# A change to a kernel

A Trainium2 kernel in Tile. Each change is traced through the code before it is run; then its result is given, and at the end why.

## The reference

~~~python
import numpy as np
import jax
import jax.numpy as jnp
def _softmax(x, axis=-1):
    return jax.nn.softmax(x, axis=axis)
def _gelu(x):
    return jax.nn.gelu(x, approximate=True)
def _silu(x):
    return jax.nn.silu(x)
def _sigmoid(x):
    return jax.nn.sigmoid(x)
def _layernorm(x, axis=-1, eps=1e-05):
    m = jnp.mean(x, axis=axis, keepdims=True)
    v = jnp.var(x, axis=axis, keepdims=True)
    return (x - m) / jnp.sqrt(v + eps)
def _scatter_add(tgt, idx, src, axis=0):
    return tgt.at[idx].add(src)
def _segment_sum(src, seg, n):
    return jax.ops.segment_sum(src, seg, n)
kernel_name = 'mk_prb_d1_jaxref_r8_bfec6f'
def setup_inputs(seed: int=0):
    np.random.seed(seed)
    _w = jnp.asarray
    def _L0_attn_setup():
        import jax, jax.numpy as jnp
        import numpy as np
        HEAD_NUM = 16
        NEG_BIG = 1000000.0
        key = jax.random.key(seed)
        ks = jax.random.split(key, 5)
        E = 128
        B, S = (1, 512)
        x = jax.random.normal(ks[0], (B, S, E), dtype=jnp.float32)
        W1 = jax.random.normal(ks[1], (E, 3 * E), dtype=jnp.float32) * (1.0 / np.sqrt(E))
        b1 = jax.random.normal(ks[2], (3 * E,), dtype=jnp.float32) * 0.02
        Wp = jax.random.normal(ks[3], (E, E), dtype=jnp.float32) * (1.0 / np.sqrt(E))
        bp = jax.random.normal(ks[4], (E,), dtype=jnp.float32) * 0.02
        return {'x': x, 'W1': W1, 'b1': b1, 'Wp': Wp, 'bp': bp}
    _L0_attn_in = _L0_attn_setup()
    def _L0_ffn_setup():
        import jax, jax.numpy as jnp
        import numpy as np
        TOP_K = 2
        def _ffn(x, gw, uw, dw):
            return jax.nn.silu(x @ gw.T) * (x @ uw.T) @ dw.T
        key = jax.random.key(seed)
        ks = jax.random.split(key, 8)
        w = lambda k, shape: jax.random.normal(k, shape, jnp.float32) * 0.02
        return dict(x=jax.random.normal(ks[0], (4, 256, 128), jnp.float32), gate_w=w(ks[1], (8, 128)), expert_gate=w(ks[2], (8, 352, 128)), expert_up=w(ks[3], (8, 352, 128)), expert_down=w(ks[4], (8, 128, 352)), shared_gate=w(ks[5], (352, 128)), shared_up=w(ks[6], (352, 128)), shared_down=w(ks[7], (128, 352)))
    _L0_ffn_in = _L0_ffn_setup()
    _d = {'L0_attn_x': _L0_attn_in['x'], 'L0_attn_W1': _L0_attn_in['W1'], 'L0_attn_b1': _L0_attn_in['b1'], 'L0_attn_Wp': _L0_attn_in['Wp'], 'L0_attn_bp': _L0_attn_in['bp'], 'L0_ffn_gate_w': _L0_ffn_in['gate_w'], 'L0_ffn_expert_gate': _L0_ffn_in['expert_gate'], 'L0_ffn_expert_up': _L0_ffn_in['expert_up'], 'L0_ffn_expert_down': _L0_ffn_in['expert_down'], 'L0_ffn_shared_gate': _L0_ffn_in['shared_gate'], 'L0_ffn_shared_up': _L0_ffn_in['shared_up'], 'L0_ffn_shared_down': _L0_ffn_in['shared_down']}
    _x0 = _d['L0_attn_x']
    _d['L0_attn_x'] = jax.random.normal(jax.random.fold_in(jax.random.key(seed), 1), (8, 512, 128), dtype=_x0.dtype)
    del _x0
    return _d
def reference(L0_attn_x, L0_attn_W1, L0_attn_b1, L0_attn_Wp, L0_attn_bp, L0_ffn_gate_w, L0_ffn_expert_gate, L0_ffn_expert_up, L0_ffn_expert_down, L0_ffn_shared_gate, L0_ffn_shared_up, L0_ffn_shared_down):
    def _L0_attn_ref(x, W1, b1, Wp, bp):
        import jax, jax.numpy as jnp
        import numpy as np
        HEAD_NUM = 16
        NEG_BIG = 1000000.0
        B, S, E = x.shape
        H = HEAD_NUM
        d = E // H
        dk = jnp.asarray(d, x.dtype) ** 0.5
        h = x @ W1 + b1
        h = jnp.swapaxes(h.reshape(B, S, H, 3 * d), 1, 2)
        q, k, v = (h[..., :d], h[..., d:2 * d], h[..., 2 * d:])
        w = jnp.einsum('bhqd,bhkd->bhqk', q, k) / dk
        mask = jnp.tril(jnp.ones((S, S), dtype=x.dtype))
        w = jax.nn.softmax(w * mask - (1.0 - mask) * NEG_BIG, axis=-1)
        a = jnp.einsum('bhqk,bhkd->bhqd', w, v)
        a = jnp.swapaxes(a, 1, 2).reshape(B, S, E)
        return a @ Wp + bp
    def _L0_ffn_ref(x, gate_w, expert_gate, expert_up, expert_down, shared_gate, shared_up, shared_down):
        import jax, jax.numpy as jnp
        import numpy as np
        TOP_K = 2
        def _ffn(x, gw, uw, dw):
            return jax.nn.silu(x @ gw.T) * (x @ uw.T) @ dw.T
        B, S, H = x.shape
        xf = x.reshape(-1, H)
        T = xf.shape[0]
        E = expert_gate.shape[0]
        shared = _ffn(xf, shared_gate, shared_up, shared_down)
        logits = xf @ gate_w.T
        probs = jax.nn.softmax(logits, axis=-1)
        topw, topi = jax.lax.top_k(probs, TOP_K)
        topw = topw / (topw.sum(-1, keepdims=True) + 1e-20)
        comb = jnp.zeros((T, E), xf.dtype).at[jnp.arange(T)[:, None], topi].add(topw)
        def body(acc, ws):
            gw, uw, dw, wcol = ws
            return (acc + _ffn(xf, gw, uw, dw) * wcol[:, None], None)
        routed, _ = jax.lax.scan(body, jnp.zeros_like(xf), (expert_gate, expert_up, expert_down, comb.T))
        return (shared + routed).reshape(B, S, H)
    x = L0_attn_x
    xn = _layernorm(x, axis=-1)
    x = x + _L0_attn_ref(xn, L0_attn_W1, L0_attn_b1, L0_attn_Wp, L0_attn_bp) + _L0_ffn_ref(xn, L0_ffn_gate_w, L0_ffn_expert_gate, L0_ffn_expert_up, L0_ffn_expert_down, L0_ffn_shared_gate, L0_ffn_shared_up, L0_ffn_shared_down)
    return x
_drawn_inputs = setup_inputs
def setup_inputs(seed=0):
    import zlib
    import numpy as np
    out = dict(_drawn_inputs(seed))
    spreads = {}
    factors = {'L0_attn_b1': 17.328,
     'L0_attn_bp': 15.961,
     'L0_ffn_gate_w': 8.0,
     'L0_ffn_expert_gate': 8.0,
     'L0_ffn_expert_up': 8.0,
     'L0_ffn_expert_down': 8.0,
     'L0_ffn_shared_gate': 5.959,
     'L0_ffn_shared_up': 5.908,
     'L0_ffn_shared_down': 5.937}
    for name, (base, spread) in spreads.items():
        noise = np.random.default_rng([zlib.crc32(name.encode()), seed]).standard_normal(out[name].shape)
        drawn = base * np.exp(spread * noise) if base else spread * noise
        out[name] = jnp.asarray(drawn.astype(out[name].dtype))
    for name, factor in factors.items():
        out[name] = (out[name] * factor).astype(out[name].dtype)
    return out
~~~

## The kernel

This version passes the check below. Lines that stand in the diff are not repeated here, as marked.

~~~python
import struct
from contextlib import ExitStack
from functools import partial
import concourse.bass as bass
import concourse.tile as tile
from concourse import mybir
from concourse.bass import ds, ts
from concourse.masks import make_identity
from concourse._compat import with_exitstack
F32 = mybir.dt.float32
I32 = mybir.dt.int32
BF16 = mybir.dt.bfloat16
AF = mybir.ActivationFunctionType
ALU = mybir.AluOpType
AX = mybir.AxisListType
PSUM = bass.MemoryType.PSUM
PE = mybir.EngineType.PE
DRAM = bass.MemoryType.DRAM
SYNC = mybir.DependencyInfo(mybir.DependencyClass.Sync, mybir.DependencyReason.DATA)
P = 128
B, S, E = 8, 512, 128
H, D = 16, 8
NC = S // P
NT = B * NC
NG = H // 4
HH = H // 2
# ... lines 27 to 42 stand in the diff
QK = 9 * D
@with_exitstack
def attn_moe_kernel(
    ctx: ExitStack,
    tc: tile.TileContext,
    x: bass.AP,
    w1q: bass.AP,
    w1k: bass.AP,
    bq: bass.AP,
    bk: bass.AP,
    w1v: bass.AP,
    bv: bass.AP,
    wp: bass.AP,
    bp: bass.AP,
    gate_w: bass.AP,
    w_exp: bass.AP,
    out: bass.AP,
):
    nc = tc.nc
    const = ctx.enter_context(tc.tile_pool(name="const", bufs=1))
    eps_sb = const.tile([P, 1], F32, name="eps_sb")
    nc.vector.memset(eps_sb, EPS)
    x_sb = const.tile([P, NT, E], F32, name="x_sb")
    w1q_sb = const.tile([E, P], F32, name="w1q_sb")
    w1k_sb = const.tile([E, P], F32, name="w1k_sb")
    bq_sb = const.tile([P, 1], F32, name="bq_sb")
    bk_sb = const.tile([P, 1], F32, name="bk_sb")
    w1v_sb = const.tile([E, H * D], F32, name="w1v_sb")
    bv_sb = const.tile([P, H, D], F32, name="bv_sb")
    gate_sb = const.tile([E, NE], F32, name="gate_sb")
    ws_sb = const.tile([P, 3 * FP], F32, name="ws_sb")
    wp_sb = const.tile([E, E], F32, name="wp_sb")
    bp_sb = const.tile([P, E], F32, name="bp_sb")
    def load_x(b):
        nc.sync.dma_start(x_sb[:, ts(b, NC), :], x[b].rearrange("(c p) e -> p c e", p=P))
    root = const.tile([P, 1], F32, name="root")
    nc.scalar.activation(root, eps_sb, AF.Sqrt)
    load_x(0)
    nc.sync.dma_start(w1q_sb, w1q)
    nc.sync.dma_start(w1k_sb, w1k)
    nc.scalar.dma_start(gate_sb, gate_w)
    nc.scalar.dma_start(bq_sb, bq)
    nc.scalar.dma_start(bk_sb, bk)
    nc.scalar.dma_start(w1v_sb, w1v)
    load_x(1)
    nc.sync.dma_start(bv_sb.rearrange("p h d -> p (h d)"), bv.to_broadcast([P, H * D]))
    for b in range(2, B):
        load_x(b)
    nc.sync.dma_start(ws_sb, w_exp[NE])
    ident = const.tile([P, P], F32, name="ident")
    make_identity(nc, ident)
    v_ext = []
    for i in range(NV):
        t = const.tile([P, NC, H, 32], F32, name=f"v_ext{i}")
        v_ext.append(t)
    qs, ks = [], []
    for i in range(NU):
        q = const.tile([P, HH, S], BF16, name=f"qs{i}")
        k = const.tile([P, HH, S], BF16, name=f"ks{i}")
        qs.append(q)
        ks.append(k)
    nc.gpsimd.memset(ks[0][64:96].rearrange("p h s -> p (h s)").bitcast(F32), PAIR_OF_ONES)
    for t in v_ext:
        nc.gpsimd.memset(t, 0.0)
        nc.gpsimd.memset(t[:, :, :, D : D + 1], 1.0)
    mask_q = const.tile([P, P], BF16, name="mask_q")
    mask_k = const.tile([P, P], BF16, name="mask_k")
    for m, sign in ((mask_q, 1), (mask_k, -1)):
        nc.gpsimd.memset(m, 0.0)
        nc.gpsimd.affine_select(
            out=m, in_=m, pattern=[[-sign, P]], compare_op=ALU.is_ge, fill=MASKED,
            base=0, channel_multiplier=sign,
        )
    ident16 = const.tile([P, P], BF16, name="ident16")
    nc.scalar.copy(ident16, ident)
    ones16 = const.tile([P, P], BF16, name="ones16")
    nc.gpsimd.memset(ones16, 1.0)
    before = const.tile([P, P], BF16, name="before")
    nc.gpsimd.affine_select(
        out=before, in_=ones16, pattern=[[1, P]], compare_op=ALU.is_gt, fill=0.0,
        base=0, channel_multiplier=-1,
    )
    count_i = const.tile([P, NB], I32, name="count_i")
    nc.gpsimd.iota(count_i, pattern=[[1, NB]], base=0, channel_multiplier=0)
    rank = const.tile([P, NE], F32, name="rank")
    for e in range(NE):
        nc.vector.memset(rank[:, e : e + 1], float(NE - e))
    upto = const.tile([P, NE, NE], F32, name="upto")
    nc.gpsimd.memset(upto, 1.0)
    nc.gpsimd.affine_select(
        out=upto, in_=upto, pattern=[[1, NE], [-1, NE]], compare_op=ALU.is_ge, fill=0.0,
        base=0, channel_multiplier=0,
    )
    xnT = const.tile([E, NT * P], F32, name="xnT")
    rows_attT = const.tile([P, NT * P], F32, name="rows_attT")
    rows = rows_attT.rearrange("p (t e) -> p t e", e=E)
    attT = rows_attT
    weight = const.tile([P, TOPK, NT], F32, name="weight")
    slot = const.tile([P, TOPK, NT], I32, name="slot")
    expert = const.tile([P, NB], I32, name="expert")
    dram1 = ctx.enter_context(tc.tile_pool(name="dram1", bufs=1, space=DRAM))
    slots = dram1.tile([NB * BLK, E], F32, name="slots")
    results = dram1.tile([NB * BLK, E], F32, name="results")
    def pool(name, bufs, **kw):
        return ctx.enter_context(tc.tile_pool(name=name, bufs=bufs, **kw))
    dram = pool("scratch", 2, space=DRAM)
    qk = pool("qk", 1)
    at = pool("at", 2)
    pr = pool("prob", 4)
    hid = pool("hid", 2)
    res = pool("res", 3)
    w_ps = pool("w_ps", 1, space=PSUM)
    m_ps = pool("m_ps", 1, space=PSUM)
    av_ps = pool("av_ps", 1, space=PSUM)
    gu_ps = pool("gu_ps", 1, space=PSUM)
    mi_ps = pool("mi_ps", 2, space=PSUM)
    def misc(shape, name, dtype=F32):
        return mi_ps.tile(shape, dtype, tag="mi", name=name)
    a_sb, in_dram, parts_of = {}, {}, {}
    def project_qk(b, i):
        if i == 0:
            p_new = qk.tile([P, 2, 3, S], BF16, name="parts")
            r_new = qk.tile([P, 2, S], F32, name="rest")
            parts_of[b] = p_new, r_new
        parts, rest = parts_of[b]
# ... lines 168 to 174 stand in the diff
        nc.scalar.copy(parts[:, i, 1, :], rest[:, i, :])
        nc.vector.tensor_tensor(parts[:, i, 2, :], rest[:, i, :], parts[:, i, 1, :], ALU.subtract)
        if i == 0:
            dq = dram.tile([3, D * H, S], BF16, name="dq")
            nc.sync.dma_start(dq.rearrange("p m s -> m p s"), parts[:, 0])
            in_dram[b] = (dq.rearrange("p (d h) s -> (p d) h s", h=H),)
        else:
            dk = dram.tile([5, D * H, S], BF16, name="dk")
# ... lines 183 to 188 stand in the diff
            nc.tensor.matmul(
                ps[:, c].rearrange("p h d -> p (h d)"),
                lhsT=xnT[:, ts(b * NC + c, P)], rhs=w1v_sb, start=True, stop=True,
            )
        nc.vector.tensor_tensor(
            v_ext[b % NV][:, :, :, :D], ps,
            bv_sb.unsqueeze(1).to_broadcast([P, NC, H, D]), ALU.add,
        )
    def fetch(u):
        b, half = divmod(u, 2)
        heads = ds(half * HH, HH)
        rows_q, rows_k = in_dram[b]
# ... lines 201 to 207 stand in the diff
        if queries:
            lhsT, rhs = q[:QK, ts(i, P)], k[:QK, : (i + 1) * P]
        else:
            lhsT, rhs = k[: QK + 3, ts(i, P)], q[: QK + 3, i * P :]
        nc.tensor.matmul(out_, lhsT=lhsT, rhs=rhs, start=True, stop=False)
    def masked(out_, m):
        nc.tensor.matmul(out_, lhsT=ident16, rhs=m, start=False, stop=True)
    TILES = [("wide", 0), ("wide", 2), ("mixed", 0), ("mixed", 2), ("half", 0)]
    NTILES = len(TILES)
    def fill(n, kind, j, queries):
        ps = (m_ps if queries else w_ps).tile([P, 2, S], F32, name="sc" if queries else "scT")
        m = mask_q if queries else mask_k
        by_width = {(i + 1) * P if queries else S - i * P: i for i in range(NC)}
        def diagonal(w):
            return w - P if queries else 0
        for t in range(2):
            if kind == "half":
                for u in range(2):
                    scores(ps[:, t, ts(u, 2 * P)], n, 2 * t + u, by_width[2 * P], queries)
                    at_ = u * 2 * P + diagonal(2 * P)
                    masked(ps[:, t, at_ : at_ + P], m)
                continue
            at_ = 0
            for w in (S,) if kind == "wide" else (3 * P, P):
                scores(ps[:, t, at_ : at_ + w], n, j + t, by_width[w], queries)
                d = at_ + diagonal(w)
                masked(ps[:, t, d : d + P], m)
                at_ += w
        return ps
    row_max = {}
    def maxima(n, kind, j):
        ps = fill(n, kind, j, True)
        if (kind, j) == TILES[0]:
            m_new = at.tile([P, 4, NC], F32, name="row_max")
            row_max[n] = m_new
        m = row_max[n]
        if kind == "wide":
            found = [(ps, m[:, j : j + 2, 3])]
        elif kind == "mixed":
            found = [
                (ps[:, :, : 3 * P], m[:, j : j + 2, 2]),
                (ps[:, :, 3 * P :], m[:, j : j + 2, 0]),
            ]
# ... lines 251 to 257 stand in the diff
        rest = at.tile([P, 16], F32, name="m_rest")
        nc.vector.scalar_tensor_tensor(parts[:, 0], m, -2.0, m, ALU.mult, ALU.add)
        nc.vector.scalar_tensor_tensor(rest, m, -1.0, parts[:, 0], ALU.mult, ALU.subtract)
        nc.vector.scalar_tensor_tensor(parts[:, 1], rest, 2.0, rest, ALU.mult, ALU.subtract)
        nc.vector.tensor_tensor(parts[:, 2], rest, parts[:, 1], ALU.subtract)
        return parts
    def shift(n, parts):
        ps = misc([48, P], "mT_ps", BF16)
        nc.tensor.transpose(ps, parts.rearrange("p r m -> p (r m)"), ident16)
        mT = at.tile([48, P], BF16, name="mT")
        nc.vector.tensor_copy(mT, ps)
        for r in range(3):
            nc.sync.dma_start(
                qs[n // 2 % NU][QK + r : QK + r + 1, ts(n % 2, 4), :].rearrange(
                    "o h (c s) -> o (h c) s", s=P
                ),
                mT[ts(r, 16)],
            )
    def weigh(n, kind, j):
        ps = fill(n, kind, j, False)
        pT = pr.tile([P, 2, S], F32, name="pT")
        nc.scalar.activation(pT, ps, AF.Exp, scale=D**-0.5)
        return pT
    def attend(n, tiles, av):
        b, g = divmod(n, NG)
        def add(jj, c, weights):
            nc.tensor.matmul(
                av[32 * jj : 32 * jj + 32, c * P :], lhsT=v_ext[b % NV][:, c, 4 * g + jj, :],
                rhs=weights, start=(c == 0), stop=(c == NC - 1), skip_group_check=True,
            )
        heads = [(j + t, pT[:, t]) for _, j, pT in reversed(tiles) for t in range(2)]
        kind = tiles[0][0]
        if kind == "wide":
            for jj, w in heads:
                add(jj, 0, w)
        elif kind == "mixed":
            for jj, w in heads:
                add(jj, 1, w[:, : 3 * P])
            for jj, w in heads:
                add(jj, 3, w[:, 3 * P :])
        else:
            for t, w in heads:
                for u in range(2):
                    add(2 * t + u, 2, w[:, ts(u, 2 * P)])
    group_sums = {}
    def evacuate(n, av):
        o_sb = at.tile([P, S], F32, name="o_sb")
        nc.scalar.copy(o_sb, av)
        group_sums[n] = o_sb
    def divide(n):
        b, g = divmod(n, NG)
        o_sb = group_sums.pop(n)
        ot = misc([P, NC, 4, 32], "ot")
        for c in range(NC):
            nc.tensor.transpose(ot[:, c].rearrange("p j s -> p (j s)"), o_sb[:, ts(c, P)], ident)
        rden = at.tile([P, NC, 4, 1], F32, name="rden")
        nc.vector.reciprocal(rden, ot[:, :, :, D : D + 1])
        if g == 0:
            a_new = at.tile([P, NC, E], F32, name="a_new")
            a_sb[b] = a_new
        nc.vector.tensor_tensor(
            a_sb[b][:, :, ts(g, 4 * D)].rearrange("p c (j d) -> p c j d", d=D),
            ot[:, :, :, :D], rden.to_broadcast([P, NC, 4, D]), ALU.mult,
        )
    def turn(b):
        ps = misc([E, S], "aT_ps")
        for c in range(NC):
            nc.tensor.transpose(ps[:, ts(c, P)], a_sb[b][:, c, :], ident)
        nc.scalar.copy(attT[:, ts(b, S)], ps)
    def offset(b):
        xb = x_sb[:, ts(b, NC), :]
        nc.gpsimd.tensor_tensor(xb, xb, bp_sb.unsqueeze(1).to_broadcast([P, NC, E]), ALU.add)
    def join(b):
        ps = misc([P, NC, E], "p_ps")
        for c in range(NC):
            nc.tensor.matmul(
                ps[:, c], lhsT=attT[:, ts(b * NC + c, P)], rhs=wp_sb, start=True, stop=True
            )
# ... lines 336 to 385 stand in the diff
        h = hidden.pop(k)
        y = misc([P, MB, E], "y")
# ... lines 388 to 414 stand in the diff
            slots, bass.IndirectOffsetOnAxis(ap=slot[:, i, t : t + 1], axis=0), rows[:, t, :], None,
        )
        if sent:
            tc.declare_no_dep(d.ins, group="sends", reason="no two pairs share a slot")
        tc.add_to_no_dep_group("sends", d.ins)
        sent.append(d.ins)
    got = {}
    def collect(t, i):
        r = later_pools["got"].tile([P, E], F32, name="r")
        nc.gpsimd.indirect_dma_start(
            r, None, results, bass.IndirectOffsetOnAxis(ap=slot[:, i, t : t + 1], axis=0)
# ... lines 426 to 477 stand in the diff
                nc.tensor.matmul(
# ... lines 479 to 500 stand in the diff
            return v.unsqueeze(2).to_broadcast([P, NT, NE])
        rank_b = rank.unsqueeze(1).to_broadcast([P, NT, NE])
        lmax = ro.tile([P, NT], F32, name="lmax")
        nc.vector.tensor_reduce(lmax, logits, AX.X, ALU.max)
        left = logits
        hots, tops = [], [lmax]
        for i in range(TOPK):
            if i:
                rest = ro.tile([P, NT, NE], F32, name="rest")
                nc.vector.scalar_tensor_tensor(rest, hots[0], MASKED, logits, ALU.mult, ALU.add)
                left = rest
                top = ro.tile([P, NT], F32, name=f"top{i}")
                nc.vector.tensor_reduce(top, left, AX.X, ALU.max)
                tops.append(top)
            cand = ro.tile([P, NT, NE], F32, name=f"cand{i}")
            nc.vector.tensor_tensor(cand, left, spread(tops[i]), ALU.is_equal)
            nc.vector.tensor_tensor(cand, cand, rank_b, ALU.mult)
            first = ro.tile([P, NT], F32, name=f"first{i}")
            nc.vector.tensor_reduce(first, cand, AX.X, ALU.max)
            hot = ro.tile([P, NT, NE], F32, name=f"hot{i}")
            nc.vector.tensor_tensor(hot, cand, spread(first), ALU.is_equal)
            hots.append(hot)
        both = ro.tile([P, NT, NE], BF16, name="both")
# ... lines 524 to 529 stand in the diff
            nc.tensor.matmul(
                place[:, t + 1 :], lhsT=ones16,
                rhs=both[:, t : t + 1].to_broadcast([P, NT - 1 - t, NE]),
                start=False, stop=False, skip_group_check=True,
            )
        nc.tensor.matmul(place, lhsT=before, rhs=both, start=False, stop=True)
        mine = ro.tile([P, NE], F32, name="mine")
        nc.vector.tensor_reduce(mine, both.rearrange("p t e -> p e t"), AX.X, ALU.add)
        mine16 = ro.tile([P, NE], BF16, name="mine16")
        nc.vector.tensor_copy(mine16, mine)
        total_ps = misc([P, NE], "total_ps")
        nc.tensor.matmul(total_ps, lhsT=ones16, rhs=mine16, start=True, stop=True)
        total = ro.tile([P, NE], F32, name="total")
        nc.vector.tensor_copy(total, total_ps)
        most = NT * P // BLK
        full_at = ro.tile([P, most], F32, name="full_at")
        nc.vector.tensor_scalar_mul(full_at, count[:, :most], float(BLK))
        over = ro.tile([P, NE, most], F32, name="over")
        nc.vector.tensor_tensor(
            over, total.unsqueeze(2).to_broadcast([P, NE, most]),
            full_at.unsqueeze(1).to_broadcast([P, NE, most]), ALU.is_gt,
        )
        blocks = ro.tile([P, NE], F32, name="blocks")
        nc.vector.tensor_reduce(blocks, over, AX.X, ALU.add)
        sums = ro.tile([P, NE, NE], F32, name="sums")
        nc.vector.tensor_tensor(
            sums, upto, blocks.unsqueeze(1).to_broadcast([P, NE, NE]), ALU.mult
        )
        ends = ro.tile([P, NE], F32, name="ends")
        nc.vector.tensor_reduce(ends, sums, AX.X, ALU.add)
        starts = ro.tile([P, NE], F32, name="starts")
        nc.vector.tensor_tensor(starts, ends, blocks, ALU.subtract)
        nc.vector.tensor_scalar_mul(starts, starts, float(BLK))
        where = ro.tile([P, NT, NE], F32, name="where")
        nc.vector.tensor_tensor(
            where, place, starts.unsqueeze(1).to_broadcast([P, NT, NE]), ALU.add
        )
        for i in range(TOPK):
            own = ro.tile([P, NT, NE], F32, name=f"own{i}")
            nc.vector.tensor_tensor(own, where, hots[i], ALU.mult)
            own_sum = ro.tile([P, NT], F32, name=f"own_sum{i}")
            nc.vector.tensor_reduce(own_sum, own, AX.X, ALU.add)
            nc.vector.tensor_copy(slot[:, i], own_sum)
        done = ro.tile([P, NB, NE], F32, name="done")
        nc.vector.tensor_tensor(
            done, count.unsqueeze(2).to_broadcast([P, NB, NE]),
            ends.unsqueeze(1).to_broadcast([P, NB, NE]), ALU.is_ge,
        )
        which = ro.tile([P, NB], F32, name="which")
        nc.vector.tensor_reduce(which, done, AX.X, ALU.add)
        nc.vector.tensor_scalar_min(expert, which, float(NE - 1))
        prob = ro.tile([P, NT, NE], F32, name="prob")
        nc.vector.tensor_tensor(prob, logits, spread(lmax), ALU.subtract)
        nc.scalar.activation(prob, prob, AF.Exp)
        psum = ro.tile([P, NT], F32, name="psum")
        nc.vector.tensor_reduce(psum, prob, AX.X, ALU.add)
        nc.vector.reciprocal(psum, psum)
        chosen = []
        for i in range(TOPK):
            p_ = ro.tile([P, NT], F32, name=f"p{i}")
            nc.vector.tensor_tensor(p_, tops[i], lmax, ALU.subtract)
            nc.scalar.activation(p_, p_, AF.Exp)
            nc.vector.tensor_tensor(p_, p_, psum, ALU.mult)
            chosen.append(p_)
        wsum = ro.tile([P, NT], F32, name="wsum")
        nc.vector.tensor_tensor(wsum, chosen[0], chosen[1], ALU.add)
        nc.vector.tensor_scalar_add(wsum, wsum, 1e-20)
        nc.vector.reciprocal(wsum, wsum)
        for i in range(TOPK):
# ... lines 599 to 639 stand in the diff
        if g == 0 and b + 1 < B:
            due(5 * n + 3, partial(project_qk, b + 1, 0))
            due(5 * n + 4, partial(project_qk, b + 1, 1))
            due(5 * n + 5, partial(project_v, b + 1))
        if g == 2:
            due(5 * n + 2, partial(offset, b))
        for i, (kind, j) in enumerate(TILES):
            step = n * NTILES + i
# ... lines 648 to 655 stand in the diff
            late = []
            if i == 1:
                av = av_ps.tile([P, S], F32, name="av")
            if i in (1, 3, 4):
# ... lines 660 to 670 stand in the diff
            due(step + 3, partial(turn, b))
            due(step + 4, partial(join, b))
    for f in late:
        f()
    while aside or beside is not None:
        do, more = next(beside, (None, []))
        if do is None and not more and not aside:
            break
        if do is not None:
            do()
        aside.extend(more)
        while aside:
            aside.pop(0)()
    for step in sorted(ready):
        for f in ready[step]:
            f()
    while gathers:
        collect(*gathers[0])
        add_up(*gathers.pop(0))
    for b in range(B):
        nc.sync.dma_start(out[b].rearrange("(c p) e -> p c e", p=P), x_sb[:, ts(b, NC), :])
_OUT = (B, S, E)
def _lay_out(inp):
    import numpy as np
    a = {k: np.asarray(v) for k, v in inp.items()}
    w1 = a["L0_attn_W1"].reshape(E, H, 3 * D)
    b1 = a["L0_attn_b1"].reshape(H, 3 * D)
    def by_dim(v):
        return np.swapaxes(v, -1, -2).reshape(*v.shape[:-2], D * H)
    def experts(name):
        return np.concatenate([a[f"L0_ffn_expert_{name}"], a[f"L0_ffn_shared_{name}"][None]], axis=0)
    pad = ((0, 0), (0, 0), (0, FP - FF))
    w_gate = np.pad(experts("gate").transpose(0, 2, 1), pad)
    w_up = np.pad(experts("up").transpose(0, 2, 1), pad)
    w_down = np.pad(experts("down"), pad)
    w_down = w_down.reshape(NE + 1, E, NF, P).transpose(0, 3, 2, 1).reshape(NE + 1, P, FP)
    arrays = {
        "x": a["L0_attn_x"],
        "w1q": by_dim(w1[:, :, :D]),
        "w1k": by_dim(w1[:, :, D : 2 * D]),
        "bq": by_dim(b1[:, :D]).reshape(P, 1),
        "bk": by_dim(b1[:, D : 2 * D]).reshape(P, 1),
        "w1v": w1[:, :, 2 * D :].reshape(E, H * D),
        "bv": b1[:, 2 * D :].reshape(1, H * D),
        "wp": a["L0_attn_Wp"],
        "bp": a["L0_attn_bp"].reshape(1, E),
        "gate_w": a["L0_ffn_gate_w"].T,
        "w_exp": np.concatenate([w_gate, w_up, w_down], axis=2),
    }
    return {f"in_{k}_dram": np.ascontiguousarray(v) for k, v in arrays.items()}
def kernel(**inputs):
    import concourse.bacc as bacc
    from concourse.bass_utils import run_bass_kernel_spmd
    nc = bacc.Bacc("TRN2", target_bir_lowering=False, num_devices=1)
    arrays = _lay_out(inputs)
    args = [
        nc.dram_tensor(k, v.shape, mybir.dt.from_np(v.dtype), kind="ExternalInput").ap()
        for k, v in arrays.items()
    ]
    args.append(nc.dram_tensor("out_0_dram", _OUT, F32, kind="ExternalOutput").ap())
    with tile.TileContext(nc) as tc:
        attn_moe_kernel(tc, *args)
    r = run_bass_kernel_spmd(nc, [arrays], core_ids=[0])
    return r.results[0]["out_0_dram"]
~~~

## The check

Each version is built for the chip and then run in the instruction-level simulator with its race detector on. The run must end, and the outputs must be finite and agree with the reference within bounds. A version can fail by a data race, a semaphore race, a deadlock, NaN or inf, wrong values, a read of memory that it has not written, or a refusal by the build. The simulator fills memory that was never written with NaN and refuses most reads of bytes that still belong to an earlier tile. Tile gives a tile its slot at its first write; tiles of one tag take their slots in the order in which the code first writes them, while other ready work may be reordered; a deadlock over slots is found when the kernel is built.

## Change 1, to the kernel above

~~~diff
--- before.py
+++ after.py
@@ -27,16 +27,18 @@
 NU = 3
 NV = 2
 AHEAD = 8
-EARLY = 10
+EARLY = 11
 NE = 8
 FF = 352
 NF = 3
 FP = NF * P
 TOPK = 2
 NP = TOPK * NT * P
+BLK = P
 MB = 2
-BLK = MB * P
-NB = NP // BLK + NE - 1
+PAIR = MB * BLK
+NB = (NP // BLK + NE - 1 + MB - 1) // MB * MB
+LAG = 4
 EPS = 1e-5
 MASKED = -1e30
 PAIR_OF_ONES = struct.unpack("<f", b"\x80\x3f\x80\x3f")[0]
@@ -168,7 +170,7 @@
         w, bias = ((w1q_sb, bq_sb), (w1k_sb, bk_sb))[i]
         ps = misc([P, S], "qk_ps")
         nc.tensor.matmul(ps, lhsT=w, rhs=xnT[:, ts(b, S)], start=True, stop=True)
-        nc.scalar.activation(parts[:, i, 0, :], ps, AF.Identity, bias=bias)
+        first = nc.scalar.activation(parts[:, i, 0, :], ps, AF.Identity, bias=bias).ins
         nc.vector.scalar_tensor_tensor(
             rest[:, i, :], ps, bias, parts[:, i, 0, :], ALU.add, ALU.subtract
         )
@@ -183,6 +185,7 @@
             nc.sync.dma_start(dk[:3].rearrange("p m s -> m p s"), parts[:, 1])
             nc.sync.dma_start(dk[3:].rearrange("p m s -> m p s"), parts[:, 1, :2])
             in_dram[b] += (dk.rearrange("p (d h) s -> (p d) h s", h=H),)
+        return first
     def project_v(b):
         ps = misc([P, NC, H, D], "v_ps")
         for c in range(NC):
@@ -201,7 +204,8 @@
         for r in range(3):
             at_ = slice(24 * r, 24 * r + 24)
             nc.sync.dma_start(qs[u % NU][at_], rows_q[:, heads])
-            nc.sync.dma_start(ks[u % NU][at_], rows_k[8 * r : 8 * r + 24, heads])
+            d = nc.sync.dma_start(ks[u % NU][at_], rows_k[8 * r : 8 * r + 24, heads])
+        return d.ins
     def scores(out_, n, jj, i, queries):
         u, h = n // 2 % NU, n % 2 * 4 + jj
         q, k = qs[u][:, h, :], ks[u][:, h, :]
@@ -251,7 +255,7 @@
         else:
             found = [(ps.rearrange("p t (u k) -> p (t u) k", u=2), m[:, :, 1])]
         for x_, out_ in found:
-            nc.vector.tensor_reduce(out_, x_, AX.X, ALU.max)
+            last["vector"] = nc.vector.tensor_reduce(out_, x_, AX.X, ALU.max).ins
     def shift_parts(n):
         m = row_max.pop(n).rearrange("p j c -> p (j c)")
         parts = at.tile([P, 3, 16], BF16, name="m_parts")
@@ -336,50 +340,59 @@
         xb = x_sb[:, ts(b, NC), :]
         nc.vector.tensor_tensor(xb, ps, xb, ALU.add)
     stream = [("shared", j) for j in range(EARLY)]
-    stream += [("routed", j) for j in range(NB)]
+    stream += [("routed", j) for j in range(NB // MB)]
     stream += [("shared", j) for j in range(EARLY, NT // MB)]
-    held, turned, hidden = {}, {}, {}
+    weights, held, turned, hidden = {}, {}, {}, {}
     later_pools = {}
     sent, stored = [], []
-    def load(k):
-        kind, j = stream[k]
-        if kind == "shared":
+    last = {}
+    def load_weights(k, c):
+        if k >= len(stream) or stream[k][0] == "shared":
             return
+        j = MB * stream[k][1] + c
         e = nc.sync.value_load(expert[0:1, j : j + 1], min_val=0, max_val=NE - 1)
         w = later_pools["wexp"].tile([P, 3 * FP], F32, name="w")
         nc.sync.dma_start(w, w_exp[ds(e, 1)].rearrange("o p f -> p (o f)"))
+        weights.setdefault(k, []).append(w)
+    def load_slots(k):
+        if k >= len(stream) or stream[k][0] == "shared":
+            return
+        j = stream[k][1]
         s = later_pools["inp"].tile([P, MB, E], F32, name="s")
-        d = nc.sync.dma_start(s, slots[ts(j, BLK)].rearrange("(c p) e -> p c e", p=P))
+        d = nc.sync.dma_start(s, slots[ts(j, PAIR)].rearrange("(c p) e -> p c e", p=P))
         for i in sent:
             tc.add_manual_dep(d.ins, i.name, SYNC, reason="any pair may be in this block")
-        held[k] = w, s
+        held[k] = s
     def turn_slots(k):
         kind, j = stream[k]
         if kind == "shared":
-            turned[k] = ws_sb, xnT[:, ts(j, BLK)]
+            turned[k] = [ws_sb], xnT[:, ts(j, PAIR)]
             return
-        w, s = held.pop(k)
-        ps = misc([E, BLK], "s_ps")
+        s = held.pop(k)
+        ps = misc([E, PAIR], "s_ps")
         for c in range(MB):
             nc.tensor.transpose(ps[:, ts(c, P)], s[:, c, :], ident)
-        sT = later_pools["inp"].tile([E, BLK], F32, name="sT")
+        sT = later_pools["inp"].tile([E, PAIR], F32, name="sT")
         nc.scalar.copy(sT, ps)
-        turned[k] = w, sT
+        turned[k] = weights[k], sT
     def chunk(k, f):
         w, sT = turned[k]
         if f == 0:
-            h_new = hid.tile([P, NF, BLK], F32, name="h")
+            h_new = hid.tile([P, NF, PAIR], F32, name="h")
             hidden[k] = h_new
         h = hidden[k]
-        gu = gu_ps.tile([P, 2, BLK], F32, name="gu")
+        gu = gu_ps.tile([P, 2, PAIR], F32, name="gu")
         for i in range(2):
-            nc.tensor.matmul(
-                gu[:, i], lhsT=w[:, ds(i * FP + f * P, P)], rhs=sT, start=True, stop=True
-            )
-        th = res.tile([P, BLK], F32, name="th")
+            for c in range(len(w)):
+                part = ts(c, PAIR // len(w))
+                nc.tensor.matmul(
+                    gu[:, i, part], lhsT=w[c][:, ds(i * FP + f * P, P)], rhs=sT[:, part],
+                    start=True, stop=True,
+                )
+        th = res.tile([P, PAIR], F32, name="th")
         nc.scalar.activation(th, gu[:, 0], AF.Tanh, scale=0.5)
         nc.vector.scalar_tensor_tensor(th, th, 1.0, gu[:, 0], ALU.add, ALU.mult)
-        nc.vector.tensor_tensor(h[:, f], gu[:, 1], th, ALU.mult)
+        last["vector"] = nc.vector.tensor_tensor(h[:, f], gu[:, 1], th, ALU.mult).ins
     def down(k):
         kind, j = stream[k]
         w, _ = turned.pop(k)
@@ -388,27 +401,27 @@
         for c in range(MB):
             for f in range(NF):
                 nc.tensor.matmul(
-                    y[:, c], lhsT=h[:, f, ts(c, P)], rhs=w[:, ds(2 * FP + f * P, P)],
+                    y[:, c], lhsT=h[:, f, ts(c, P)],
+                    rhs=w[c % len(w)][:, ds(2 * FP + f * P, P)],
                     start=(f == 0), stop=(f == NF - 1),
                 )
         if kind == "routed":
             o = res.tile([P, MB, E], F32, name="o")
             nc.scalar.copy(o, y)
-            nc.sync.dma_start(results[ts(j, BLK)].rearrange("(c p) e -> p c e", p=P), o)
+            nc.sync.dma_start(results[ts(j, PAIR)].rearrange("(c p) e -> p c e", p=P), o)
             stored.append(j)
             return
         xb = x_sb[:, ts(j, MB), :]
         nc.vector.scalar_tensor_tensor(xb, y, 0.5, xb, ALU.mult, ALU.add)
     def experts():
-        load(0)
-        load(1)
         turn_slots(0)
         for k in range(len(stream)):
             yield partial(chunk, k, 0), [partial(down, k - 1)] if k else []
             yield partial(chunk, k, 1), [partial(turn_slots, k + 1)] if k + 1 < len(stream) else []
+            load_weights(k + 1, 1)
+            load_weights(k + 2, 0)
+            load_slots(k + 2)
             yield partial(chunk, k, 2), []
-            if k + 2 < len(stream):
-                load(k + 2)
         yield None, [partial(down, len(stream) - 1)]
     def send(i, t):
         d = nc.gpsimd.indirect_dma_start(
@@ -426,52 +439,85 @@
         )
         got[t, i] = r
     def add_up(t, i):
-        nc.vector.scalar_tensor_tensor(
-            x_sb[:, t, :], got.pop((t, i)), weight[:, i, t : t + 1], x_sb[:, t, :],
-            ALU.mult, ALU.add,
-        )
+        with tc.issue_after(last["vector"]):
+            nc.vector.scalar_tensor_tensor(
+                x_sb[:, t, :], got.pop((t, i)), weight[:, i, t : t + 1], x_sb[:, t, :],
+                ALU.mult, ALU.add,
+            )
     order = ctx.enter_context(tc.manual_schedule(engines={PE}))
+    beside = experts()
+    aside = []
+    late = []
+    total_steps = B * NG * NTILES
+    ready = {}
+    def due(step, f):
+        ready.setdefault(step, []).append(f)
+    def look(t):
+        n, i = divmod(t, NTILES)
+        maxima(n, *TILES[i])
+        if i == NTILES - 1:
+            parts = shift_parts(n)
+            due(t - AHEAD + 1, partial(shift, n, parts))
+    def side(step, most):
+        for f in ready.pop(step, []):
+            f()
+        for _ in range(most):
+            if aside:
+                aside.pop(0)()
+    def extra():
+        do, more = next(beside, (None, []))
+        if do is not None:
+            do()
+        aside.extend(more)
+    def ahead(t):
+        look(t)
+        extra()
+        side(t - AHEAD, 1)
     with tc.tile_pool(name="ln", bufs=3) as ln, tc.tile_pool(name="router", bufs=1) as ro:
         count = ro.tile([P, NB], F32, name="count")
-        nc.scalar.copy(count, count_i)
+        nc.gpsimd.tensor_copy(count, count_i)
         logits = ro.tile([P, NT, NE], F32, name="logits")
         zeros = ro.tile([P, 1, E], F32, name="zeros")
         nc.gpsimd.memset(zeros, 0.0)
-        def clear():
-            step = 10
-            for at_ in range(0, NB * MB, step):
-                n = min(step, NB * MB - at_)
-                nc.sync.dma_start(
-                    slots[at_ * P : (at_ + n) * P].rearrange("(c p) e -> p c e", p=P),
-                    zeros.to_broadcast([P, n, E]),
+        mv = ro.tile([P, NT, 2], F32, name="mv")
+        rstd = ro.tile([P, NT], F32, name="rstd")
+        less = ro.tile([P, NT], F32, name="less")
+        def clear(behind):
+            step = 12
+            for at_ in range(0, NB, step):
+                d = nc.gpsimd.dma_start(
+                    slots[at_ * P : (at_ + step) * P].rearrange("(c p) e -> p c e", p=P),
+                    zeros.to_broadcast([P, step, E]),
                 )
+                tc.add_manual_dep(d.ins, behind.name, SYNC, reason="the queues are theirs till then")
+        def scale(b0, b1):
+            for t in range(b0 * NC, b1 * NC):
+                stats = ln.tile([P, 6], F32, name="stats")
+                nc.vector.bn_stats(stats, x_sb[:, t, :])
+                nc.vector.bn_aggr(mv[:, t, :], stats)
+            these = slice(b0 * NC, b1 * NC)
+            std = ln.tile([P, (b1 - b0) * NC], F32, name=f"std{b0}", bufs=1)
+            nc.scalar.activation(std, mv[:, these, 1], AF.Sqrt, bias=eps_sb)
+            nc.vector.reciprocal(rstd[:, these], std)
+            nc.vector.scalar_tensor_tensor(
+                less[:, these], mv[:, these, 0], -1.0, rstd[:, these], ALU.mult, ALU.mult
+            )
         def norm(b):
-            mv = ro.tile([P, NC, 2], F32, name=f"mv{b}")
-            for c in range(NC):
-                stats = ln.tile([P, 6], F32, name="stats")
-                nc.vector.bn_stats(stats, x_sb[:, b * NC + c, :])
-                nc.vector.bn_aggr(mv[:, c, :], stats)
-            std = ln.tile([P, NC], F32, name="std")
-            nc.scalar.activation(std, mv[:, :, 1], AF.Sqrt, bias=eps_sb)
-            rstd = ln.tile([P, NC], F32, name="rstd")
-            nc.vector.reciprocal(rstd, std)
-            less = ln.tile([P, NC], F32, name="less")
-            nc.vector.scalar_tensor_tensor(less, mv[:, :, 0], -1.0, rstd, ALU.mult, ALU.mult)
             tp = misc([E, S], "tp")
             for c in range(NC):
                 t = b * NC + c
                 if c % 2:
                     nc.scalar.activation(
                         rows[:, t, :], x_sb[:, t, :], AF.Identity,
-                        bias=less[:, c : c + 1], scale=rstd[:, c : c + 1],
+                        bias=less[:, t : t + 1], scale=rstd[:, t : t + 1],
                     )
                 else:
                     nc.vector.scalar_tensor_tensor(
-                        rows[:, t, :], x_sb[:, t, :], rstd[:, c : c + 1],
-                        less[:, c : c + 1].to_broadcast([P, E]), ALU.mult, ALU.add,
+                        rows[:, t, :], x_sb[:, t, :], rstd[:, t : t + 1],
+                        less[:, t : t + 1].to_broadcast([P, E]), ALU.mult, ALU.add,
                     )
                 nc.tensor.transpose(tp[:, ts(c, P)], rows[:, t, :], ident)
-            nc.scalar.copy(xnT[:, ts(b, S)], tp)
+            return nc.scalar.copy(xnT[:, ts(b, S)], tp).ins
         def gate(b):
             lg = misc([P, NC, NE], "lg")
             for c in range(NC):
@@ -479,22 +525,30 @@
                     lg[:, c, :], lhsT=xnT[:, ts(b * NC + c, P)], rhs=gate_sb, start=True, stop=True
                 )
             nc.scalar.copy(logits[:, ts(b, NC), :], lg)
-        norm(0)
+        scale(0, 1)
+        first = norm(0)
         project_qk(0, 0)
-        project_qk(0, 1)
-        fetch(0)
-        norm(1)
+        first_k = project_qk(0, 1)
+        behind = fetch(0)
         project_v(0)
         gate(0)
         for i in range(1, NU):
             nc.sync.dma_start(ks[i][QK : QK + 3], ks[0][QK : QK + 3])
         fetch(1)
-        for b in range(2, B):
+        clear(behind)
+        with tc.issue_after(first):
+            scale(1, 3)
+        scale(3, B)
+        with tc.issue_after(first_k):
+            norm(1)
+        gate(1)
+        for b in range(2, 4):
             norm(b)
-            gate(b - 1)
-            if b == 2:
-                clear()
-        gate(B - 1)
+            gate(b)
+        for b in range(4, B):
+            ahead(b - 4)
+            norm(b)
+            gate(b)
         nc.sync.dma_start(wp_sb, wp)
         nc.sync.dma_start(bp_sb, bp.to_broadcast([P, E]))
         def spread(v):
@@ -524,6 +578,8 @@
         nc.vector.tensor_tensor(both, hots[0], hots[1], ALU.add)
         none = ro.tile([P, NT, NE], BF16, name="none")
         nc.vector.memset(none, 0.0)
+        for t in range(B - 4, B - 2):
+            ahead(t)
         place = misc([P, NT, NE], "place")
         nc.tensor.matmul(place, lhsT=before, rhs=none, start=True, stop=False)
         for t in range(NT - 1):
@@ -599,41 +655,17 @@
             nc.vector.scalar_tensor_tensor(
                 weight[:, i], chosen[i], 0.5, wsum, ALU.mult, ALU.mult
             )
-    later_pools["wexp"] = pool("wexp", 3)
+    later_pools["wexp"] = pool("wexp", 5)
     later_pools["inp"] = pool("inp", 3)
     later_pools["got"] = pool("got", 16)
     for i in range(TOPK):
         for t in range(NT):
             send(i, t)
-    beside = experts()
-    aside = []
-    late = []
-    total = B * NG * NTILES
+    for t in range(B - 2, AHEAD):
+        ahead(t)
     gathers = [(t, i) for t in range(NT) for i in range(TOPK)]
-    ready = {}
-    def due(step, f):
-        ready.setdefault(step, []).append(f)
-    def look(t):
-        n, i = divmod(t, NTILES)
-        maxima(n, *TILES[i])
-        if i == NTILES - 1:
-            parts = shift_parts(n)
-            due(t - AHEAD + 1, partial(shift, n, parts))
-    def side(step, most):
-        for f in ready.pop(step, []):
-            f()
-        for _ in range(most):
-            if aside:
-                aside.pop(0)()
-    def extra():
-        do, more = next(beside, (None, []))
-        if do is not None:
-            do()
-        aside.extend(more)
-    for t in range(AHEAD):
-        look(t)
-        extra()
-        side(t - AHEAD, 1)
+    spare = total_steps + AHEAD - NF * len(stream)
+    alone = {total_steps - 2 - 2 * i for i in range(spare)}
     for n in range(B * NG):
         b, g = divmod(n, NG)
         waiting = []
@@ -648,8 +680,9 @@
             if i == 3 and n % 2 == 1 and (n + 3) // 2 < 2 * B:
                 fetch((n + 3) // 2)
             waiting.append((kind, j, weigh(n, kind, j)))
-            extra()
-            if step + AHEAD < total:
+            if step not in alone:
+                extra()
+            if step + AHEAD < total_steps:
                 look(step + AHEAD)
             for f in late:
                 f()
@@ -660,11 +693,11 @@
                 late = [partial(attend, n, waiting, av)]
                 waiting = []
             side(step, 1)
-            if len(stored) == NB:
-                for _ in range(3):
+            if len(stored) == NB // MB:
+                for _ in range(2 + step % 2):
                     if gathers:
                         collect(*gathers[0])
-                        due(step + 4, partial(add_up, *gathers.pop(0)))
+                        due(step + LAG, partial(add_up, *gathers.pop(0)))
         late.append(partial(evacuate, n, av))
         due(step + 2, partial(divide, n))
         if g == NG - 1:
~~~

### Trace

1. Hunks in order.
 - Constants: EARLY 11, BLK 128, PAIR 256, NB rounded up to even, LAG.
 - `project_qk` and `fetch` return instructions; `maxima` and `chunk` record `last["vector"]`.
 - Expert stream: 36 routed pairs, two `wexp` tiles each, `slots`/`results` addressed by PAIR, matmuls split by half.
 - `add_up` sits inside `issue_after`. `look`, `side`, `extra`, `due` move up, with a new `ahead`.
 - `count` moves to GpSimd. `clear` moves to the GpSimd queue with a manual dependency. Statistics move to `scale`, tiles `mv`, `rstd`, `less`.
 - `ahead` calls are spread over norm and router. `wexp` gets 5 bufs. `alone`, gather pace and LAG are new.

2. Constants. NP = 2*32*128 = 8192, so NB = (64+7+1)//2*2 = 72. Used blocks are at most 64+7 = 71. `slots` and `results` have 72*128 = 9216 rows. An expert gets at most 4096 rows; `most = NT * P // BLK` = 32 thresholds 0, 128, ..., 3968, so the count of `is_gt` is the ceiling. Block 71 past every end gives `which` = 8, clipped to 7 by `tensor_scalar_min`. Indices stay in range.

3. Stream length. 11 shared, 36 routed, 5 shared: 52 items, 156 chunks. `spare` = 160+8-156 = 12; `alone` = 158, 156, ..., 136. Calls of `extra`: 8 in `ahead` plus 148 in the loop, exactly 156. The final `yield None` is taken by the tail, which runs `down(51)`. `range(B-4, B)` with b from 4 gives t = 0..3, then 4, 5, then 6, 7: eight in order.

4. Do early generator steps need `later_pools` before they exist? At t = 2 the third `next` runs `load_weights(1, 1)`, `load_weights(2, 0)` and `load_slots(2)`; all are shared and return. t = 5 is the same with k = 1. The first routed item is k = 11, asked for at k = 9, chunk index 29, loop step 21. By then the pools exist, and all 64 `send` calls were traced before `ahead(6)`.

5. Is `weights[11]` complete when used? `load_weights(11, 0)` and `load_slots(11)` run at k = 9. `turn_slots(11)` runs at (10, 1), when the list has one tile. `load_weights(11, 1)` runs at (10, 2). `turned[k] = weights[k], sT` stores the list itself and `setdefault(k, []).append(w)` appends to that same list, so `chunk(11, 0)` sees length 2. Closed by the shared reference.

6. Can `wexp` lock up? First writes: 11/0, 11/1, 12/0, 12/1, 13/0 fill five slots. The sixth, 13/1, is traced at (12, 2) and takes 11/0's slot; its last reader is `down(11)`, queued at (12, 0) and popped by `side(step, 1)` in that step. 14/0 takes 11/1's slot the same way. At the end, k = 46 is used by `down(46)` at (47, 0), and no later weights are requested. `aside` gains at most one item per step and loses one, also in `alone` steps. In code order each reuse follows its release. `s` and `sT` have three slots with shorter lives; `h` has two, `down(k-1)` being traced before `chunk(k+1, 0)`.

7. SBUF, bytes per partition, all visible.
 - Const: x, v_ext, xnT and rows 65536; qs/ks 49152; seven 512-byte tiles 3584; ws 4608; five bf16 squares 1280; count_i and expert 576; upto, weight and slot 768; six small ones at 32, 192. Sum 125696.
 - qk 10240, at 2*4640 = 9280, prob 16384, hid 6144, res 6144: 173888.
 - wexp 5*4608 = 23040, inp 6144, got 8192: 211264.
 - The Trainium skill's SBUF page gives about 208 KiB usable. That leaves about 1,600 bytes. During the router, `ln` and `ro` need under 20 KiB and close before the later pools open. Tight, but it fits.

8. PSUM. w_ps 2 banks, m_ps 2, av 1, gu 1, mi 2: eight. `gu` is 2*256*4 = 2 KiB. Do four `start=True` matmuls in one bank damage one another? The PSUM page says `first_mm` clears bits and leaves data; each matmul is its own finished group over disjoint columns. In `y`, column half c finishes its three `f` matmuls before the next half starts. No sum is lost. `part = ts(c, 128)` matches `sT` columns for block 2j+c, and `rhs=w[c % len(w)]` picks the same expert for output half c.

9. Does early work read unwritten data or spoil inputs? `ahead(0)` comes at b = 4. `maxima(0, ...)` reads `qs[0]` and `ks[0]` rows below 72, written by `fetch(0)`. t up to 7 reaches k = 2, xnT columns 512..767, written by `norm(1)`. `down(0)` at t = 3 modifies `x_sb` chunks 0 and 1 after `norm(0)` was traced; `down(1)` at t = 6 likewise. `scale(3, B)` reads other batches. Shift parts of n = 0 are made at t = 4, due at -3, and fired at t = 5 by `side(-3)`. No key is skipped.

10. mi slots around the router: is one held across an `ahead`? `place` is first written after `ahead(4)` and `ahead(5)`; until `where` reads it, only `total_ps` needs the other slot. `ahead(6)` follows `where`. PE runs in code order, so no cycle forms.

11. `scale(1, 3)`, `scale(3, B)`: mv slots 4..11 and 12..31, and `scale(0, 1)` filled 0..3. Norm reads index t, always written before. `bufs=1` is a keyword of `tile` that no printed line elsewhere uses; the distinct names std0, std1 and std3 make it harmless if accepted. GpSimd `tensor_copy` of int32 to fp32 in SBUF touches no PSUM.

12. `clear`: 72/12 = six full writes covering 9216 rows. Each waits for `behind`, the last `ks[0]` DMA, traced earlier; the GpSimd memsets that DMA needs are earlier still. Could a send pass a clear? Both write tile `slots`; `declare_no_dep` names the group "sends", to which no clear was added, so Tile keeps the order by semaphore. The loads still name every send with SYNC.

13. Gathers. `stored` reaches 36 with `down(46)`, chunk index 141, step 133. The 27 remaining steps at 2 or 3 each cover 64, and the tail takes any rest. Is `got` exhausted? An `add_up` runs in `side` four steps later, before that step's collects, so four steps' worth, 10 tiles, are live, of 16. All rows of `results` come from 36 stores of 256. `last["vector"]` is set by `maxima` long before, and the NoSync edges point to earlier instructions, so no cycle.

14. Names. The router's `total` no longer meets the loop's count, now `total_steps`. `first = norm(0)` is consumed by `issue_after(first)` before the router rebinds it. `partial(project_qk, ...)` ignores the new return value.

15. Weighing. No fault was established. The riskiest new accesses are the two weight tiles per pair, closed by the shared list in `turned[k] = weights[k], sT` and by `down(k)` preceding each slot's reuse. What remains is the margin of about 1,600 bytes and builder limits that the printed lines do not show, such as sync registers for 72 `value_load` calls. The forecast is that the version passes.

Verdict before the run: it passes the check (chance of passing: 85 in 100).

### Result

The version passed the check.

## Why change 1 passed

A near version gave wrong values:

~~~text
output 0 (8, 512, 128): relative error 2.970e-01 (under 2e-2 is asked for); farthest at (0, 5, 122): 12.576578140258789 for -21.850608825683594
~~~

From that version to this one:

~~~diff
--- before.py
+++ after.py
@@ -375,5 +375,5 @@
         sT = later_pools["inp"].tile([E, PAIR], F32, name="sT")
         nc.scalar.copy(sT, ps)
-        turned[k] = weights.pop(k), sT
+        turned[k] = weights[k], sT
     def chunk(k, f):
         w, sT = turned[k]
~~~

Most fragile is the two-step filling of a pair's weight list. `load_weights(k + 2, 0)` appends the first tile; `turn_slots(k + 1)` is queued with chunk 1 and taken in that step; only the next resumption of the generator runs `load_weights(k + 1, 1)`. So `turned[k] = weights[k], sT` stores a list holding one tile. It works because the same list stays in `weights`, and `weights.setdefault(k, []).append(w)` then adds the second tile to it before `chunk(k, 0)`.

The near version had `weights.pop(k)` there. The later append then built a fresh list that no one reads, and `turned` kept one tile. With `len(w)` equal to 1, `part = ts(c, PAIR // len(w))` spans all 256 columns, and `w[c % len(w)]` in `down` is `w[0]` for both halves. The second block is computed with the first block's expert. Shapes stay legal, so the message shows finite wrong values, relative error 2.970e-01. Only pairs whose two blocks belong to different experts are spoiled; the token at (0, 5, 122) likely used such a block. The rule is Python's, read from the code: a popped list no longer receives appends made through its old key.

On a chip. No chip run of this version is shown, and a pass in the simulator leaves that open.

The trace in hindsight. The forecast was right. Step 5 decided it: it found one tile in the list at `turn_slots(11)` and closed on the shared reference, exactly what the near version broke. The result settles the doubts of step 15: the build accepts the margin of about 1,600 bytes and the 72 `value_load` calls. It also accepts `bufs=1` on `tile`, which step 11 left conditional. Step 12 inferred Tile's ordering of clears before sends from the group name; the clean race detector agrees with it for this run.

To carry over. When a change fills a per-item list in two steps around a hand-over, check that the hand-over keeps the object the later append reaches, since code sized by `len(w)` accepts a short list silently.
